# A change to a kernel

A Trainium2 kernel in Tile. Each change is traced through the code before it is run; then its result is given, and at the end why.

## The inputs

From the reference program:

~~~python
kernel_name = 'mk_adj_resnorm_d2_adj_256_a046ff'
def setup_inputs(seed: int = 0):
    np.random.seed(seed)
    _w = jnp.asarray
    def _rec_inputs():
        import jax
        import jax.numpy as jnp
        _gk = jax.random.key(seed)
        x = -0.0003929 + 0.9999 * jax.random.normal(jax.random.fold_in(_gk, 1), (16, 1024, 256), jnp.float32)
        _w = (1.0 + jnp.arange(1024, dtype=jnp.float32)) ** -0.5
        _w = _w / _w.mean()
        _pij = jnp.clip(0.03125 * _w[:, None] * _w[None, :], 0.0, 1.0)
        _a = jax.random.uniform(jax.random.fold_in(_gk, 2), (1024, 1024)) < _pij
        _a = jnp.logical_or(_a, jnp.swapaxes(_a, -1, -2))
        _a = jnp.logical_or(_a, jnp.eye(1024, dtype=bool))
        _af = _a.astype(jnp.float32)
        _af = _af * jax.random.uniform(jax.random.fold_in(_gk, 3), (1024, 1024), jnp.float32, 0.05, 1)
        adj = _af
        return x, adj
    x, adj = _rec_inputs()
    def _L0_gnn_setup():
        import jax, jax.numpy as jnp
        import numpy as np
        EPS = 1e-05
        def _batchnorm(x, gamma, beta):
            mu = jnp.mean(x, axis=0)
            var = jnp.var(x, axis=0)
            return (x - mu) * jax.lax.rsqrt(var + EPS) * gamma + beta
        key = jax.random.key(seed)
        ks = jax.random.split(key, 4)
        b, n, d, h, o = (32, 2048, 256, 512, 256)
        features = jax.random.normal(ks[0], (b, n, d), dtype=jnp.float32)
        A = jax.random.uniform(ks[1], (n, n), dtype=jnp.float32)
        lim1 = float(np.sqrt(6.0 / (d + h)))
        W1 = jax.random.uniform(ks[2], (h, d), minval=-lim1, maxval=lim1, dtype=jnp.float32)
        b1 = jnp.zeros((h,), jnp.float32)
        lim2 = float(np.sqrt(6.0 / (h + o)))
        W2 = jax.random.uniform(ks[3], (o, h), minval=-lim2, maxval=lim2, dtype=jnp.float32)
        b2 = jnp.zeros((o,), jnp.float32)
        g1 = jnp.ones((h,), jnp.float32)
        be1 = jnp.zeros((h,), jnp.float32)
        g2 = jnp.ones((o,), jnp.float32)
        be2 = jnp.zeros((o,), jnp.float32)
        return {'features': features, 'A': A, 'W1': W1, 'b1': b1, 'g1': g1, 'be1': be1, 'W2': W2, 'b2': b2, 'g2': g2, 'be2': be2}
    _L0_gnn_all = _L0_gnn_setup()
    _L0_gnn_in = {k: v for k, v in _L0_gnn_all.items() if k in ('W1', 'b1', 'g1', 'be1', 'W2', 'b2', 'g2', 'be2', )}
    del _L0_gnn_all
    def _L1_gnn_setup():
        import jax, jax.numpy as jnp
        import numpy as np
        HEADS = 4
        key = jax.random.key(seed)
        k1, k2, k3 = jax.random.split(key, 3)
        B, N, C = (16, 1024, 256)
        x = jax.random.normal(k1, (B, N, C), dtype=jnp.float32)
        para = jnp.ones((1, C, 32, 32), dtype=jnp.float32)
        adj = jax.random.normal(k2, (N, N), dtype=jnp.float32)
        kv_w = jax.random.normal(k3, (C, 2 * C), dtype=jnp.float32) * 0.02
        return {'x': x, 'para': para, 'adj': adj, 'kv_w': kv_w}
    _L1_gnn_all = _L1_gnn_setup()
    _L1_gnn_in = {k: v for k, v in _L1_gnn_all.items() if k in ('para', 'kv_w', )}
    del _L1_gnn_all
    return {
        "x": x,
        "adj": adj,
        "L0_gnn_W1": _L0_gnn_in["W1"],
        "L0_gnn_b1": _L0_gnn_in["b1"],
        "L0_gnn_g1": _L0_gnn_in["g1"],
        "L0_gnn_be1": _L0_gnn_in["be1"],
        "L0_gnn_W2": _L0_gnn_in["W2"],
        "L0_gnn_b2": _L0_gnn_in["b2"],
        "L0_gnn_g2": _L0_gnn_in["g2"],
        "L0_gnn_be2": _L0_gnn_in["be2"],
        "L1_gnn_para": _L1_gnn_in["para"],
        "L1_gnn_kv_w": _L1_gnn_in["kv_w"],
    }
~~~

## The kernel

This version passes the check below. Parts that the changes do not touch are left out, as marked.

~~~python
from contextlib import ExitStack
import concourse.bass as bass
import concourse.tile as tile
from concourse import mybir
from concourse.bass import ts
from concourse.masks import make_identity
from concourse._compat import with_exitstack
F32 = mybir.dt.float32
AF = mybir.ActivationFunctionType
OP = mybir.AluOpType
AX = mybir.AxisListType
PSUM = bass.MemoryType.PSUM
DRAM = bass.MemoryType.DRAM
P = 128
EPS = 1e-5
HEADS = 4
@with_exitstack
def gnn_norm_attention_kernel(
    ctx: ExitStack,
    tc: tile.TileContext,
    x: bass.AP,
    adj: bass.AP,
    W1: bass.AP,
    b1: bass.AP,
    g1: bass.AP,
    be1: bass.AP,
    W2: bass.AP,
    b2: bass.AP,
    g2: bass.AP,
    be2: bass.AP,
    para: bass.AP,
    kv_w: bass.AP,
    out: bass.AP,
):
    nc = tc.nc
    B, N, C = x.shape
    H = W1.shape[0]
    NT = N // P
    CT = C // P
    HT = H // P
    FB = 512
    NH = N // FB
    HD = C // HEADS
    scale = (1.0 + 1e-6) / (HD**0.5 + 1e-6)
    const = ctx.enter_context(tc.tile_pool(name="const", bufs=1))
    dram = ctx.enter_context(tc.tile_pool(name="dram", bufs=1, space=DRAM))
    ctx.enter_context(tc.manual_schedule())
    ident = const.tile([P, P], F32, name="ident")
    make_identity(nc, ident)
    ones = const.tile([P, 1], F32, name="ones")
    nc.vector.memset(ones, 1.0)
    mhalf = const.tile([P, NT], F32, name="mhalf")
    nc.vector.memset(mhalf, -0.5)
    def rsqrt(dst, src, add):
        n = src.shape[1]
        if add:
            nc.gpsimd.tensor_scalar(dst, src, add, None, op0=OP.add)
            src = dst
        nc.gpsimd.tensor_tensor(dst, src, mhalf[:, :n], OP.pow)
    def load_vec(src, n, name):
        t = const.tile([P, n], F32, name=name)
        with nc.allow_non_contiguous_dma(reason="a few hundred numbers"):
            nc.sync.dma_start(t, src.rearrange("(c p) -> p c", p=P))
        return t
    yT_all = dram.tile([B, P, CT, N], F32, name="yT")
    yT_dram = [yT_all[b] for b in range(B)]
    c_dram = [dram.tile([NT, P], F32, name=f"crow_d{b}") for b in range(B)]
    LDP = 2
    s2 = const.tile([P, CT], F32, name="s2")
    t2 = const.tile([P, CT], F32, name="t2")
# ... lines 71 to 91 left out
    with ExitStack() as l0:
        w0 = l0.enter_context(tc.tile_pool(name="w0", bufs=1))
        hp = l0.enter_context(tc.tile_pool(name="hp", bufs=9))
        W1T = w0.tile([P, CT, H], F32, name="W1T")
        W2T = w0.tile([P, HT, C], F32, name="W2T")
        st1 = w0.tile([P, HT, B * NH, 6], F32, name="st1")
        units = [(b, h) for b in range(B) for h in range(NH)]
        KEEP = 4
        h_dram = [dram.tile([P, HT, FB], F32, name=f"h{u}") for u in range(len(units) - KEEP)]
        hT = {}
        st2 = w0.tile([P, CT, B * NH, 6], F32, name="st2")
        aggT = []
        def bn_affine(st, c, g, be, bias, s, t, name):
            col = slice(c, c + 1)
            mv = w0.tile([P, 2], F32, name=f"mv_{name}{c}")
            nc.vector.bn_aggr(mv, st[:, c].rearrange("p k s -> p (k s)"))
            rs = w0.tile([P, 1], F32, name=f"rs_{name}{c}")
            rsqrt(rs, mv[:, 1:2], EPS)
            mu = w0.tile([P, 1], F32, name=f"mu_{name}{c}")
            nc.vector.tensor_add(mu, mv[:, 0:1], bias[:, col])
            nc.vector.tensor_sub(mu, bias[:, col], mu)
            nc.vector.tensor_mul(s[:, col], rs, g[:, col])
            nc.vector.scalar_tensor_tensor(t[:, col], mu, s[:, col], be[:, col], op0=OP.mult, op1=OP.add)
        s1 = w0.tile([P, HT], F32, name="s1")
        t1 = w0.tile([P, HT], F32, name="t1")
        with ExitStack() as ph1:
            ahp = ph1.enter_context(tc.tile_pool(name="ahp", bufs=1))
            xp = ph1.enter_context(tc.tile_pool(name="xp", bufs=2))
            tmp = ph1.enter_context(tc.tile_pool(name="tmp", bufs=1))
            aggp = ph1.enter_context(tc.tile_pool(name="aggp", bufs=2))
            ps = ph1.enter_context(tc.tile_pool(name="ps1", bufs=4, space=PSUM))
            adj_r = adj.rearrange("(c p) m -> p c m", p=P)
            A = []
            for i in range(0, NT, 2):
                t = hp.tile([P, 2, N], F32, tag="h", name=f"A{i}")
# ... lines 127 to 129 left out
            def load_x(b):
                if b < B:
                    xts[b] = xp.tile([P, NT, C], F32, tag="x", name=f"x{b}")
                    nc.sync.dma_start(xts[b], x[b].rearrange("(c p) d -> p c d", p=P))
            wn = xp.tile([P, HT * C + CT * H], F32, tag="x", name="wn")
# ... lines 135 to 142 left out
            AhT = ahp.tile([P, NT, N], F32, name="AhT")
            KB = FB // P
            row = w0.tile([P, NT], F32, name="row")
            col = w0.tile([P, NH, NT], F32, name="col")
            diag = w0.tile([P, NT], F32, name="diag")
            scr = w0.tile([P, P], F32, name="scr")
            junk = aggp.tile([P, CT, N], F32, tag="agg", name="junk")
            for h in range(NH):
# ... lines 151 to 161 left out
                for j in range(NT):
                    p = ps.tile([P, FB], F32, tag="ah"[j % 2], name="pat")
# ... lines 164 to 170 left out
            deg = w0.tile([P, NT], F32, name="deg")
# ... lines 172 to 174 left out
            dinv = w0.tile([P, NT], F32, name="dinv")
            rsqrt(dinv, deg, 0.0)
            def scale_half(h):
                p = ps.tile([P, FB], F32, tag="h", name="pdr")
                for k in range(KB):
                    i = h * KB + k
                    nc.tensor.transpose(p[:, ts(k, P)], dinv[:, i : i + 1].to_broadcast([P, P]), ident)
                for j in range(NT):
                    t = AhT[:, j, ts(h, FB)]
                    nc.vector.scalar_tensor_tensor(t, t, dinv[:, j : j + 1], p, op0=OP.mult, op1=OP.mult)
            for c in range(HT):
                p = ps.tile([P, FB], F32, tag="a", name="pw1")
# ... lines 187 to 189 left out
            for c in range(CT):
                p = ps.tile([P, FB], F32, tag="a", name="pw2")
# ... lines 192 to 196 left out
            KN = NT // 2
            bq = [[AhT[:, i * KN : (i + 1) * KN, ts(h, FB)] for h in range(NH)] for i in range(2)]
            T = ahp.tile([P, 3, KN, FB], F32, name="T")
            t3, t2_, t4 = (T[:, i] for i in range(3))
            sx = {}
            def sums_b():
                nc.vector.tensor_sub(t3, bq[1][1], bq[0][1])
                nc.vector.tensor_sub(bq[0][1], bq[0][1], bq[0][0])
                nc.vector.tensor_sub(t2_, bq[1][1], bq[0][1])
                nc.vector.tensor_sub(t4, bq[1][0], t2_)
            def blocks_x(b):
                return [[xts[b][:, i * KN : (i + 1) * KN, ts(c, P)] for i in range(2)] for c in range(CT)]
            def sums_x(b):
                if b < B:
                    (x00, x01), (x10, x11) = blocks_x(b)
                    t = xp.tile([P, 3, KN, P], F32, tag="s", name=f"sx{b}")
                    nc.gpsimd.tensor_sub(t[:, 0], x00, x10)
                    nc.gpsimd.tensor_add(x10, x10, x11)
                    nc.gpsimd.tensor_sub(t[:, 1], x10, x00)
                    nc.gpsimd.tensor_sub(t[:, 2], x01, t[:, 1])
                    sx[b] = t
            def aggregate(b):
                g = aggp.tile([P, CT, N], F32, tag="agg", name=f"agg{b}")
                aggT.append(g)
                out_q = [[g[:, c, ts(h, FB)] for h in range(NH)] for c in range(CT)]
                if b == 0:
                    for h in range(NH):
                        for c in range(CT):
                            p = ps.tile([P, FB], F32, tag="a", name="pa")
# ... lines 226 to 236 left out
                else:
# ... lines 238 to 241 left out
                    def product(n):
                        p = ps.tile([P, FB], F32, tag="a", name="pa")
                        for k in range(KN):
                            nc.tensor.matmul(p, xs[n][:, k, :], bs[n][:, k, :], start=(k == 0), stop=(k == KN - 1))
                        return p
                    u, v = (tmp.tile([P, FB], F32, tag=n, name=f"{n}{b}") for n in "uv")
                    yield from seven(product, u, v, out_q)
                load_x(b + 2)
            HH = H // 2
            wq = [[W1T[:, j, ts(i, HH)] for j in range(CT)] for i in range(2)]
            SW = w0.tile([P, 4, HH], F32, name="SW")
            def sums_w():
                nc.gpsimd.tensor_add(SW[:, 0], wq[1][0], wq[1][1])
                nc.gpsimd.tensor_sub(SW[:, 1], SW[:, 0], wq[0][0])
                nc.gpsimd.tensor_sub(SW[:, 2], wq[0][0], wq[1][0])
                nc.gpsimd.tensor_sub(SW[:, 3], wq[0][1], SW[:, 1])
            def hidden_blocks(b):
# ... lines 259 to 262 left out
                for u in unit:
                    hT[u] = hp.tile([P, HT, FB], F32, tag="h", name=f"hT{u}")
                nc.gpsimd.tensor_sub(b01, b11, b01)
                def half(f):
                    def product(n):
                        p = ps.tile([P, FB], F32, tag="h", name="ph")
                        nc.tensor.matmul(p, ws[n][:, ts(f, P)], bs[n], start=True, stop=True)
                        return p
                    def done(i, h):
                        nc.vector.bn_stats(st1[:, i * (HT // 2) + f, unit[h], :], out_q[i][h])
                    out_q = [[hT[unit[h]][:, i * (HT // 2) + f, :] for h in range(NH)] for i in range(2)]
                    u, v = (tmp.tile([P, FB], F32, tag=f"{n}{f}", name=f"{n}{f}_{b}") for n in "uv")
                    return seven(product, u, v, out_q, done)
                halves = [half(f) for f in range(HT // 2)]
                for k in range(7):
                    for g in halves:
                        next(g)
                    if k == 0:
                        nc.gpsimd.tensor_add(b00, b00, b01)
                    if k == 1:
                        nc.gpsimd.tensor_sub(b10, b10, b00)
                    if k == 3:
                        nc.gpsimd.tensor_sub(b01, b11, b00)
                    if k >= 5:
                        u = unit[k - 5]
                        if u < len(units) - KEEP:
                            nc.sync.dma_start(h_dram[u], hT.pop(u))
                    yield
            def hidden(b, h, f):
                p = ps.tile([P, FB], F32, tag="h", name="ph")
                for k in range(CT):
                    nc.tensor.matmul(
                        p,
                        W1T[:, k, ts(f, P)],
                        aggT[b][:, k, ts(h, FB)],
                        start=(k == 0),
                        stop=(k == CT - 1),
                    )
                return p
            sums_x(1)
            sums_w()
            for b in range(B):
                other = hidden_blocks(b - 1) if b > 0 else iter(())
                for k, _ in enumerate(aggregate(b)):
                    next(other, None)
                    if b > 0 and k == 3:
# ... lines 309 to 311 left out
            for f in range(HT):
                for h in range(NH):
                    u = (B - 1) * NH + h
                    if f == 0:
                        hT[u] = hp.tile([P, HT, FB], F32, tag="h", name=f"hT{u}")
# ... lines 317 to 320 left out
        right = lambda name, bufs: ctx.enter_context(tc.tile_pool(name=name, bufs=bufs, side="right"))
        keep = right("keep", 1)
        ldp = right("ldp", LDP)
        accp = right("accp", 2)
        RD = keep.tile([P, B * NT + 1, HEADS], F32, name="RD")
        ones32 = keep.tile([P, 32], F32, name="ones32")
        nc.gpsimd.memset(ones32, 1.0)
        kvw = keep.tile([P, CT, 2 * C], F32, name="kvw")
        para_sb = keep.tile([P, CT, N], F32, name="para_sb")
        adj_sb = keep.tile([P, NT, N], F32, name="adj_sb")
        yts, xrs = {}, {}
        def load_weights(k):
            if k == 1:
                nc.sync.dma_start(kvw, kv_w.rearrange("(c p) f -> p c f", p=P))
            if 1 <= k <= NT // 2:
                i = 2 * (k - 1)
                nc.sync.dma_start(
                    adj_sb[:, i : i + 2, :], adj[i * P : (i + 2) * P, :].rearrange("(c p) m -> p c m", p=P)
                )
            if k == NT // 2 + 1:
                nc.sync.dma_start(para_sb, para.rearrange("o (c p) h w -> p c (o h w)", p=P))
        def load(b, j):
            yts[b, j] = ldp.tile([P, CT, 2 * P], F32, tag="yt", name=f"yt{b}_{j}")
            xrs[b, j] = ldp.tile([P, 2, C], F32, tag="xr", name=f"xr{b}_{j}")
            fetch_rows(b, j)
        def fetch_rows(b, j):
            nc.sync.dma_start(yts[b, j], yT_dram[b][:, :, ts(j, 2 * P)])
            nc.sync.dma_start(xrs[b, j], x[b, ts(j, 2 * P), :].rearrange("(a p) c -> p a c", p=P))
        with ExitStack() as ph2:
            yp = ph2.enter_context(tc.tile_pool(name="yp", bufs=3))
            tmp = ph2.enter_context(tc.tile_pool(name="tmp2", bufs=2))
            ps = ph2.enter_context(tc.tile_pool(name="ps2", bufs=8, space=PSUM, reuse_waits="tile"))
            KF = HT // 2
            wq = [[W2T[:, j * KF : (j + 1) * KF, ts(i, P)] for j in range(2)] for i in range(CT)]
            SV = tmp.tile([P, 4, KF, P], F32, tag="SV", bufs=1, name="SV")
            nc.gpsimd.tensor_add(SV[:, 0], wq[1][0], wq[1][1])
            nc.gpsimd.tensor_sub(SV[:, 1], SV[:, 0], wq[0][0])
            nc.gpsimd.tensor_sub(SV[:, 2], wq[0][0], wq[1][0])
            nc.gpsimd.tensor_sub(SV[:, 3], wq[0][1], SV[:, 1])
            ws = {1: wq[0][0], 2: wq[0][1], 3: SV[:, 3], 4: wq[1][1], 5: SV[:, 0], 6: SV[:, 1], 7: SV[:, 2]}
            KB_ = KEEP // NH
            pairs = [list(range(B - KB_, B))] + [[b, b + 1] for b in range(0, B - KB_, 2)]
            def fetch(u):
                hT[u] = hp.tile([P, HT, FB], F32, tag="h", name=f"hL{u}")
                nc.sync.dma_start(hT[u], h_dram[u])
            def first(u, fs=range(HT)):
                for f in fs:
                    nc.scalar.activation(
                        hT[u][:, f, :], hT[u][:, f, :], AF.Relu, bias=t1[:, f : f + 1], scale=s1[:, f : f + 1]
                    )
            def second(b, final):
# ... lines 372 to 375 left out
                ys = [yp.tile([P, CT, FB], F32, tag="y", bufs=4, name=f"y{u}") for u in unit]
                def product(n):
                    p = ps.tile([P, FB], F32, tag="a", name="po")
                    for k in range(KF):
                        nc.tensor.matmul(p, ws[n][:, k, :], bs[n][:, k, :], start=(k == 0), stop=(k == KF - 1))
                    return p
                def done(c, h):
                    nc.vector.bn_stats(st2[:, c, b * NH + h, :], ys[h][:, c, :])
                    if final and (c, h) in ((1, 1), (0, 1)):
                        bn_affine(st2, c, g2t, be2t, b2t, s2, t2, "bn2")
                u, v = (tmp.tile([P, FB], F32, tag=n, name=f"{n}2_{b}") for n in "uv")
                out_q = [[ys[h][:, c, :] for h in range(NH)] for c in range(CT)]
                for k, _ in enumerate(seven(product, u, v, out_q, done)):
                    if k == 0:
                        nc.gpsimd.tensor_add(b00, b00, b01)
                    if k == 1:
                        nc.gpsimd.tensor_sub(b10, b10, b00)
                    if k == 3:
                        nc.gpsimd.tensor_sub(b01, b11, b00)
                    if k >= 5:
                        nc.sync.dma_start(yT_dram[b][:, :, ts(k - 5, FB)], ys[k - 5])
                        if k == 6:
                            for u_ in unit:
                                hT.pop(u_)
                    yield
            for fs in (range(KF), range(KF, HT)):
                for h in range(NH):
                    for b in pairs[0]:
                        first(b * NH + h, fs)
            for k, pair in enumerate(pairs):
                ahead = [b * NH + h for b in pairs[k + 1] for h in range(NH)] if k + 1 < len(pairs) else []
                for u in ahead:
                    fetch(u)
                load_weights(k)
                if not ahead:
                    for j in range(LDP):
                        load(0, j)
                    for j in range(LDP, NT // 2):
                        t = accp.tile([P, 2, FB], F32, tag="acc", name=f"first{j}")
                        yts[0, j] = t[:, 0, :].rearrange("p (c n) -> p c n", c=CT)
                        xrs[0, j] = t[:, 1, :].rearrange("p (a c) -> p a c", a=2)
                        fetch_rows(0, j)
                gens = [second(b, not ahead and b == pair[-1]) for b in pair]
                for n in range(7):
                    for g in gens:
                        next(g)
                    if 2 <= n and ahead:
                        first(ahead.pop(0))
    NP = HEADS // 2
    den_lo, den_hi = 1e-20, 1e30
    def ln_stats(sm, r, name):
        n = r.shape[1]
        mv = sm.tile([P, n, 2], F32, tag="mv", name=f"mv_{name}")
        for a in range(n):
            st = sm.tile([P, 6], F32, tag="st", bufs=2, name=f"st_{name}_{a}")
            nc.vector.bn_stats(st, r[:, a, :])
            nc.vector.bn_aggr(mv[:, a, :], st)
        rs = sm.tile([P, n], F32, tag="rs", name=f"rs_{name}")
        rsqrt(rs, mv[:, :, 1], EPS)
        return mv, rs
    def ln_apply(r, mv, rs):
        nc.vector.tensor_scalar(r, r, mv[:, 0, 0:1], rs, op0=OP.subtract, op1=OP.mult)
    def fast():
      with ExitStack() as fx:
        pool = lambda name, bufs, **k: fx.enter_context(tc.tile_pool(name=name, bufs=bufs, **k))
        x1p = pool("x1p", 11)
        x1Tp = pool("x1Tp", 1)
        crp = pool("crp", 1)
        wgp = pool("wgp", NT)
        kp = pool("kp", 2 * CT)
        qp = pool("qp", 2 * CT + 1)
        vp = pool("vp", 2)
        ep = pool("ep", 6)
        otp = pool("otp", 3)
        sm = pool("sm", 6)
        rp = pool("rp", 2)
        ps_s = pool("ps_s", 2, space=PSUM)
        ps_t = pool("ps_t", 4, space=PSUM)
        x1s, x1Ts, css, crows, mvs, wgs = {}, {}, {}, {}, {}, {}
        kTs, qTs, vs, S, E, ACC, O, OT, DT = {}, {}, {}, {}, {}, {}, {}, {}, {}
        pg, hcs = {}, {}
        def bn2(b, j):
            for c in range(CT):
                t = yts[b, j][:, c, :]
                nc.scalar.activation(t, t, AF.Identity, bias=t2[:, c : c + 1], scale=s2[:, c : c + 1])
        def begin(b):
            x1Ts[b] = x1Tp.tile([P, CT, N], F32, tag="x1T", name=f"x1T_{b}")
            css[b] = sm.tile([P, NT], F32, tag="cs", bufs=2, name=f"cs_{b}")
        def ln1_a(b, j):
            p = ps_t.tile([P, 2, C], F32, tag="t", name="py")
            for a in range(2):
                for c in range(CT):
                    nc.tensor.transpose(p[:, a, ts(c, P)], yts[b, j][:, c, ts(a, P)], ident)
            x1s[b, j] = x1p.tile([P, 2, C], F32, tag="x1", name=f"x1_{b}_{j}")
            nc.vector.tensor_add(x1s[b, j], p, xrs[b, j])
            mvs[b, j] = ln_stats(sm, x1s[b, j], f"a{b}_{j}")
        def ln1_b(b, j):
            mv, rs = mvs.pop((b, j))
            for a in range(2):
                r = x1s[b, j][:, a, :]
                nc.vector.scalar_tensor_tensor(
                    r,
                    r,
                    mv[:, a, 0:1],
                    rs[:, a : a + 1].to_broadcast([P, C]),
                    op0=OP.subtract,
                    op1=OP.mult,
                    accum_out=css[b][:, 2 * j + a : 2 * j + a + 1],
                )
        def x1_t(b, j):
            p = ps_t.tile([P, CT, 2 * P], F32, tag="t", name="px")
            for a in range(2):
                for c in range(CT):
                    nc.tensor.transpose(p[:, c, ts(a, P)], x1s[b, j][:, a, ts(c, P)], ident)
            nc.scalar.copy(x1Ts[b][:, :, ts(j, 2 * P)], p)
        def means(b):
            nc.vector.tensor_scalar_mul(css[b], css[b], 1.0 / C)
            hcs[b] = sm.tile([P, NT], F32, tag="hcs", bufs=2, name=f"hcs_{b}")
            nc.vector.tensor_scalar_mul(hcs[b], css[b], 0.5)
        def crow(b):
            crows[b] = crp.tile([P, N], F32, tag="crow", name=f"crow_{b}")
            if b == 0:
                for h in range(NH):
                    p = ps_t.tile([P, FB], F32, tag="t", name="pc")
                    for k in range(FB // P):
                        j = h * (FB // P) + k
                        nc.tensor.transpose(p[:, ts(k, P)], css[b][:, j : j + 1].to_broadcast([P, P]), ident)
                    nc.scalar.copy(crows[b][:, ts(h, FB)], p)
                return
            p = ps_t.tile([P, FB], F32, tag="t", name="pc")
            nc.tensor.transpose(p[:NT, :P], css[b], ident)
            t = crows[b][:NT, :P]
            nc.scalar.copy(t, p[:NT, :P])
            nc.sync.dma_start(c_dram[b], t)
            nc.sync.dma_start(crows[b], c_dram[b].rearrange("j p -> (j p)").partition_broadcast(P))
        def wg_a(b, i):
            t = wgp.tile([P, N], F32, tag="wg", name=f"wg_{b}_{i}")
            wgs[b, i] = t
            if i % 2:
                nc.scalar.activation(t, crows[b], AF.Tanh, bias=hcs[b][:, i : i + 1], scale=-0.5)
                ti = t.bitcast(mybir.dt.int32)
                nc.vector.tensor_scalar(ti, ti, -(2**31), None, op0=OP.bitwise_or)
            else:
                nc.scalar.activation(t, crows[b], AF.Abs, bias=css[b][:, i : i + 1], scale=-1.0)
                nc.scalar.activation(t, t, AF.Tanh, scale=-0.5)
        def wg_b(b, i):
            t = wgs[b, i]
            nc.vector.scalar_tensor_tensor(t, t, 1.0, adj_sb[:, i, :], op0=OP.add, op1=OP.mult)
        def keys(b, c, h):
            if h == 0:
                kTs[b, c] = kp.tile([P, N], F32, tag="kT", name=f"kT_{b}_{c}")
            p = ps_t.tile([P, FB], F32, tag="t", name="pk")
            for k in range(CT):
                nc.tensor.matmul(
                    p, kvw[:, k, ts(c, P)], x1Ts[b][:, k, ts(h, FB)], start=(k == 0), stop=(k == CT - 1)
                )
            (nc.vector.tensor_copy if b == 0 else nc.scalar.copy)(kTs[b, c][:, ts(h, FB)], p)
        def values(b, j):
            if j == 0:
                vs[b] = vp.tile([P, NT, C], F32, tag="v", name=f"v_{b}")
            p = ps_t.tile([P, FB], F32, tag="t", name="pv")
# ... lines 537 to 546 left out
        def graph(b, m):
            h, c, k = m // (CT * NT), m // NT % CT, m % NT
            if k == 0:
                pg[b] = ps_t.tile([P, FB], F32, tag="t", name="pg")
            nc.tensor.matmul(
                pg[b], x1s[b, k // 2][:, k % 2, ts(c, P)], wgs[b, k][:, ts(h, FB)], start=(k == 0), stop=(k == NT - 1)
            )
            if k == NT - 1:
                queries(b, c, h, pg[b])
        def queries(b, c, h, p):
            qs = qTs[b, c, h] = qp.tile([P, FB], F32, tag="qT", name=f"qT_{b}_{c}_{h}")
            nc.vector.tensor_mul(qs, p, para_sb[:, c, ts(h, FB)])
            nc.vector.tensor_scalar(qs, qs, 0.0, scale, op0=OP.max, op1=OP.mult)
        def step(g):
            b, s = divmod(g, NS)
            hf, pair, cp = s // (NP * NT // 2), s // (NT // 2) % NP, s % (NT // 2)
            return b, hf, pair, cp
        def scores(g):
            b, hf, pair, cp = step(g)
            for a in range(2):
                cb = 2 * cp + a
                t = ps_s.tile([P, 2, FB], F32, tag="s", name=f"s{g}_{a}")
# ... lines 569 to 578 left out
        def exps(g):
            for a in range(2):
                E[g, a] = ep.tile([P, 2, FB], F32, tag="e", name=f"e{g}_{a}")
                nc.scalar.activation(E[g, a], S.pop((g, a)), AF.Exp)
        def sums(g):
            b, hf, pair, cp = step(g)
            if cp == 0:
                ACC[b, hf, pair] = accp.tile([P, 2, FB], F32, tag="acc", name=f"acc{g}")
                nc.vector.tensor_add(ACC[b, hf, pair], E[g, 0], E[g, 1])
            else:
                for a in range(2):
                    nc.vector.tensor_add(ACC[b, hf, pair], ACC[b, hf, pair], E[g, a])
        def attend(g):
            b, hf, pair, cp = step(g)
            if cp == 0:
                O[b, hf, pair] = [ps_t.tile([P, FB], F32, tag="t", name=f"o{g}_{r}") for r in range(2)]
# ... lines 595 to 606 left out
            if cp == NT // 2 - 1:
                t = otp.tile([P, FB], F32, tag=f"ot{pair}", bufs=2 - pair, name=f"ot{g}")
# ... lines 609 to 612 left out
        def dens(b, hf):
            p = ps_t.tile([P, FB], F32, tag="t", name="pd")
            for pair in range(NP):
                acc = ACC.pop((b, hf, pair))
                for h in range(2):
                    k = 32 * (2 * pair + h)
                    nc.tensor.matmul(p[k : k + 32, :], ones32, acc[:, h, :], start=True, stop=True)
            DT[b, hf] = otp.tile([P, FB], F32, tag="dt", bufs=1, name=f"dt{b}_{hf}")
            nc.scalar.copy(DT[b, hf], p)
        R = {}
        KB = FB // P
        def recips(b, hf):
            p = ps_t.tile([P, KB, P], F32, tag="t", name="pr")
            for k in range(KB):
                nc.tensor.transpose(p[:, k, :], DT[b, hf][:, ts(k, P)], ident)
            i = b * NT + hf * KB
            nc.vector.reciprocal(
                RD[:, i : i + KB, :], p.rearrange("p k (h r) -> p k h r", r=32)[:, :, :, 0]
            )
        def finish_a(b, j):
            hf, k = divmod(2 * j, KB)
            p = ps_t.tile([P, 2, C], F32, tag="t", name="pf")
# ... lines 635 to 638 left out
            r = pool_r[0].tile([P, 2, C], F32, tag=pool_r[1], name=f"r_{b}_{j}")
# ... lines 640 to 647 left out
            nm = sm.tile([P, 2], F32, tag="nm", name=f"nm_{b}_{j}")
# ... lines 649 to 652 left out
            R[b, j] = (r, rs, nm)
        def finish_b(b, j):
            r, rs, nm = R.pop((b, j))
            for a in range(2):
                nc.scalar.activation(
                    r[:, a, :], r[:, a, :], AF.Identity, bias=nm[:, a : a + 1], scale=rs[:, a : a + 1]
                )
            nc.sync.dma_start(out[b, ts(j, 2 * P), :].rearrange("(a p) c -> p a c", p=P), r)
        last = (B - 1) * NT
        def range_so_far():
            flat = RD[:, :last, :].rearrange("p a h -> p (a h)")
            for k, op in enumerate((OP.max, OP.max, OP.min, OP.min)):
                if k % 2 == 0:
                    nc.vector.tensor_reduce(RD[:, B * NT, k : k + 1], flat, AX.X, op)
                else:
                    nc.vector.tensor_copy(RD[:, B * NT, k : k + 1], RD[:, B * NT, k - 1 : k])
        badi = []
        def range_all():
            flat = RD[:, last:, :].rearrange("p a h -> p (a h)")
            mm = sm.tile([P, 4], F32, tag="mm", bufs=1, name="mm")
            nc.vector.tensor_reduce(mm[:, 0:1], flat, AX.X, OP.max)
            nc.vector.tensor_reduce(mm[:, 1:2], flat, AX.X, OP.min)
            nc.vector.tensor_scalar(mm[:, 2:3], mm[:, 0:1], 1.0 / den_lo, None, op0=OP.is_le)
            nc.vector.tensor_scalar(mm[:, 3:4], mm[:, 1:2], 1.0 / den_hi, None, op0=OP.is_ge)
            pf = ps_t.tile([P, FB], F32, tag="t", name="pflag")
            nc.tensor.matmul(pf[:1, :2], ones, mm[:, 2:4], start=True, stop=True)
            bad = sm.tile([1, 2], F32, tag="bad", bufs=1, name="bad")
            nc.vector.tensor_scalar(bad, pf[:1, :2], -1.0, float(P), op0=OP.mult, op1=OP.add)
            badi.append(keep.tile([1, 1], mybir.dt.int32, name="badi"))
            nc.vector.tensor_add(badi[0], bad[:, 0:1], bad[:, 1:2])
        NS = NT // 2 * NP * NH
        NC = NS // 2
        at = {}
        def put(w, t, f, *a):
            at.setdefault(w * NC + t, []).append((f, a))
        WG = (2, 2, 2, 2)
        KV = (3, 3, 2)
        QG = (4, 7, 7, 7, 7)
        for b in range(B):
            for hf in range(NH):
                t = (hf + 1) * (NC // NH)
                put(b, t, dens, b, hf)
                put(b, t + 1, recips, b, hf)
                for k in range(KB // 2):
                    put(b, t + 1 + k, finish_a, b, hf * (KB // 2) + k)
                    late = NC - t - 2 - k if b == B - 1 and hf == 0 else 0
                    put(b, t + 2 + k + late, finish_b, b, hf * (KB // 2) + k)
            if b == 0:
                continue
            put(b - 2, 2, begin, b)
            for j in range(NT // 2):
                put(b - 2, j, load, b, j)
                put(b - 2, j + 1, bn2, b, j)
                put(b - 2, j + 2, ln1_a, b, j)
                put(b - 2, j + 3, ln1_b, b, j)
                put(b - 2, j + 4, x1_t, b, j)
            put(b - 2, NC - 2, means, b)
            put(b - 2, NC - 1, crow, b)
            i = 0
            for t, n in enumerate(WG):
                for i in range(i, i + n):
                    put(b - 1, t, wg_a, b, i)
                    put(b - 1, t, wg_b, b, i)
                i += 1
            kv = [(keys, (b, c, h)) for c in range(CT) for h in range(NH)]
            kv += [(values, (b, j)) for j in range(0, NT, 2)]
            for t, n in enumerate(KV):
                for _ in range(n):
                    f, a = kv.pop(0)
                    put(b - 1, t, f, *a)
            m = 0
            for t, n in enumerate(QG):
                for m in range(m, m + n):
                    put(b - 1, NC - len(QG) + t, graph, b, m)
                m += 1
        put(B - 1, 4, range_so_far)
        put(B - 1, NC + 1, range_all)
        nsteps = B * NS
        order = (dens, recips, finish_a, finish_b, x1_t, ln1_a, ln1_b, means, load, crow)
        rank = {f: k for k, f in enumerate(order)}
        short = (dens, recips, finish_a, x1_t, ln1_a, crow)
        long = (keys, values, graph)
        def spread(few, many):
            res, done = [], 0
            for k, fa in enumerate(few):
                upto = len(many) * (k + 1) // (len(few) + 1)
                res += many[done:upto] + [fa]
                done = upto
            return res + many[done:]
        def arrange(pieces):
            first = [fa for fa in pieces if fa[0] is dens]
            gate = [fa for fa in pieces if fa[0] in (wg_a, wg_b)]
            many = [fa for fa in pieces if fa[0] in long]
            first += [fa for fa in pieces if fa[0] is bn2]
            few = [fa for fa in pieces if fa not in first + gate + many]
            few.sort(key=lambda fa: rank.get(fa[0], len(rank)))
            few_pe = [fa for fa in few if fa[0] in short]
            order = spread(many, few_pe) if len(many) < len(few_pe) else spread(few_pe, many)
            if few_pe and many and order[0][0] in long:
                order.remove(few_pe[0])
                order.insert(0, few_pe[0])
            for fa in few:
                if fa[0] not in short:
                    at_ = 0
                    for k, o in enumerate(order):
                        if o[0] in rank and rank[o[0]] <= rank.get(fa[0], len(rank)):
                            at_ = k + 1
                    order.insert(at_, fa)
            pairs = [gate[k : k + 2] for k in range(0, len(gate), 2)]
            res = spread(order, pairs) if order else pairs
            flat = []
            for o in res:
                flat += o if isinstance(o, list) else [o]
            return first + flat
        def ln1_b0(j):
            mv, rs = mvs.pop((0, j))
            nm = sm.tile([P, 2], F32, tag="nm", name=f"nm_a{j}")
            for a in range(2):
                nc.gpsimd.tensor_scalar(
                    nm[:, a : a + 1], mv[:, a, 0:1], rs[:, a : a + 1], -1.0, op0=OP.mult, op1=OP.mult
                )
            for a in range(2):
                r = x1s[0, j][:, a, :]
                i = 2 * j + a
                nc.scalar.activation(
                    r, r, AF.Identity, bias=nm[:, a : a + 1], scale=rs[:, a : a + 1], accum_out=css[0][:, i : i + 1]
                )
        def gate0(i):
            wg_a(0, i)
            wg_b(0, i)
        PG0 = []
        def graph0(k):
            if k == 0:
                PG0.extend(ps_s.tile([P, 2, FB], F32, tag="s", name=f"pg0_{h}") for h in range(NH))
            for h in range(NH):
                for c in range(CT):
                    nc.tensor.matmul(
                        PG0[h][:, c, :],
                        x1s[0, k // 2][:, k % 2, ts(c, P)],
                        wgs[0, k][:, ts(h, FB)],
                        start=(k == 0),
# ... lines 794 to 797 left out
                    for c in range(CT):
                        queries(0, c, h, PG0[h][:, c, :])
        begin(0)
        for f in (bn2, ln1_a):
            for j in range(NT // 2):
                f(0, j)
        ln1_b0(0)
        ln1_b0(1)
        x1_t(0, 0)
        x1_t(0, 1)
        ln1_b0(2)
        ln1_b0(3)
        for c in range(CT):
            keys(0, c, 0)
        x1_t(0, 2)
        x1_t(0, 3)
        means(0)
        crow(0)
        gate0(0)
        for c in range(CT):
# ... lines 818 to 824 left out
        def opening(s):
            k = s + NC
            if 0 <= k < NC:
                for i in range(3 + 2 * k, min(5 + 2 * k, NT)):
                    gate0(i)
                graph0(k)
        NK = NT // 2
        for t in range(min(at) // 2, max(max(at) // 2, nsteps // NK - 1) + 1):
            g = NK * t
            now = [p for s in (2 * t, 2 * t + 1) for p in [(opening, (s,))] + arrange(at.get(s, []))]
            behind = max((k + 1 for k, fa in enumerate(now) if fa[0] in short), default=0)
            for k in range(len(now) + 1):
                if k == behind and 0 <= g < nsteps:
# ... lines 838 to 856 left out
    def general(b):
      with ExitStack() as gx:
        one = gx.enter_context(tc.tile_pool(name="one", bufs=1))
        two = gx.enter_context(tc.tile_pool(name="two", bufs=2))
        sm = gx.enter_context(tc.tile_pool(name="smg", bufs=2))
        ps_s = gx.enter_context(tc.tile_pool(name="gs", bufs=1, space=PSUM))
        ps_t = gx.enter_context(tc.tile_pool(name="gt", bufs=2, space=PSUM))
        ps_o = gx.enter_context(tc.tile_pool(name="go", bufs=1, space=PSUM))
        yt = one.tile([P, CT, N], F32, name="g_yt")
        nc.sync.dma_start(yt, yT_all[bass.ds(b, 1)].rearrange("o p c n -> p (o c) n"))
        x1 = one.tile([P, NT, C], F32, name="g_x1")
        nc.sync.dma_start(x1, x[bass.ds(b, 1)].rearrange("o (c p) d -> p (o c) d", p=P))
        x1T = one.tile([P, CT, N], F32, name="g_x1T")
        cs = one.tile([P, NT], F32, name="g_cs")
        for c in range(CT):
            nc.vector.tensor_scalar(
                yt[:, c, :], yt[:, c, :], s2[:, c : c + 1], t2[:, c : c + 1], op0=OP.mult, op1=OP.add
            )
        for j in range(NT):
            r = x1[:, j, :]
            p = ps_t.tile([P, FB], F32, tag="t", name="g_py")
            for c in range(CT):
                nc.tensor.transpose(p[:, ts(c, P)], yt[:, c, ts(j, P)], ident)
            nc.vector.tensor_add(r, p[:, :C], r)
            ln_apply(r, *ln_stats(sm, r.unsqueeze(1), f"g{j}"))
            nc.vector.tensor_reduce(cs[:, j : j + 1], r, AX.X, OP.add)
            p = ps_t.tile([P, FB], F32, tag="t", name="g_px")
            for c in range(CT):
                nc.tensor.transpose(p[:, ts(c, P)], r[:, ts(c, P)], ident)
            nc.scalar.copy(x1T[:, :, ts(j, P)], p[:, :C].rearrange("p (c n) -> p c n", c=CT))
        nc.vector.tensor_scalar_mul(cs, cs, 1.0 / C)
        crow = one.tile([P, N], F32, name="g_crow")
        for j in range(NT):
            p = ps_t.tile([P, FB], F32, tag="t", name="g_pc")
            nc.tensor.transpose(p[:, :P], cs[:, j : j + 1].to_broadcast([P, P]), ident)
            nc.scalar.copy(crow[:, ts(j, P)], p[:, :P])
        wg = one.tile([P, NT, N], F32, name="g_wg")
        for i in range(NT):
            t = wg[:, i, :]
            nc.scalar.activation(t, crow, AF.Abs, bias=cs[:, i : i + 1], scale=-1.0)
            nc.scalar.activation(t, t, AF.Tanh, scale=-0.5)
            nc.vector.scalar_tensor_tensor(t, t, 1.0, adj_sb[:, i, :], op0=OP.add, op1=OP.mult)
        kT = one.tile([P, CT, N], F32, name="g_kT")
        qT = one.tile([P, CT, N], F32, name="g_qT")
        v = one.tile([P, NT, C], F32, name="g_v")
        for c in range(CT):
            for h in range(NH):
                p = ps_t.tile([P, FB], F32, tag="t", name="g_pk")
# ... lines 905 to 909 left out
                p = ps_t.tile([P, FB], F32, tag="t", name="g_pg")
                for k in range(NT):
                    nc.tensor.matmul(
                        p, x1[:, k, ts(c, P)], wg[:, k, ts(h, FB)], start=(k == 0), stop=(k == NT - 1)
                    )
                qs = qT[:, c, ts(h, FB)]
                nc.vector.tensor_mul(qs, p, para_sb[:, c, ts(h, FB)])
                nc.vector.tensor_scalar(qs, qs, 0.0, scale, op0=OP.max, op1=OP.mult)
        for j in range(NT):
            p = ps_t.tile([P, FB], F32, tag="t", name="g_pv")
# ... lines 920 to 922 left out
        for i in range(NT):
            o = ps_o.tile([P, C], F32, tag="o", name="g_o")
            den = sm.tile([P, HEADS], F32, tag="den", name="g_den")
            for h in range(HEADS):
                p0 = (h % 2) * HD
                s = ps_s.tile([P, N], F32, tag="s", name="g_s")
# ... lines 929 to 936 left out
                nm = sm.tile([P, 1], F32, tag="nm", name="g_nm")
                nc.vector.reduce_max(nm, s, AX.X, negate=True)
                e = two.tile([P, N], F32, tag="e", name="g_e")
                nc.scalar.activation(e, s, AF.Exp, bias=nm, scale=1.0, accum_out=den[:, h : h + 1])
                et = two.tile([P, N], F32, tag="et", name="g_et")
                for m in range(NH):
                    p = ps_t.tile([P, FB], F32, tag="t", name="g_pe")
# ... lines 944 to 951 left out
            r = two.tile([P, C], F32, tag="r", name="g_r")
# ... lines 953 to 961 left out
_INS = [
# ... lines 963 to 975 left out
_OUTS = [((16, 1024, 256), "float32")]
def kernel(**inputs):
# ... lines 978 to 984 left out
    for name in _INS:
        a = _np.ascontiguousarray(inputs[name])
        arrays[f"in_{name}_dram"] = a
        args.append(
            nc.dram_tensor(f"in_{name}_dram", a.shape, _mybir.dt.from_np(a.dtype), kind="ExternalInput").ap()
        )
    for i, (shape, dtype) in enumerate(_OUTS):
        dt = _mybir.dt.from_np(_np.dtype(dtype))
        args.append(nc.dram_tensor(f"out_{i}_dram", shape, dt, kind="ExternalOutput").ap())
# ... lines 994 to 999 left out
~~~

## The check

Each version is built for the chip and then run in the instruction-level simulator with its race detector on. The run must end, and the outputs must be finite and agree with the reference within bounds. A version can fail by a data race, a semaphore race, a deadlock, NaN or inf, wrong values, a read of memory that it has not written, or a refusal by the build. The simulator fills memory that was never written with NaN and refuses most reads of bytes that still belong to an earlier tile. Tile gives a tile its slot at its first write; tiles of one tag take their slots in the order in which the code first writes them, while other ready work may be reordered; a deadlock over slots is found when the kernel is built.

## Change 1, to the kernel above

~~~diff
--- before.py
+++ after.py
@@ -62,8 +62,12 @@
         with nc.allow_non_contiguous_dma(reason="a few hundred numbers"):
             nc.sync.dma_start(t, src.rearrange("(c p) -> p c", p=P))
         return t
-    yT_all = dram.tile([B, P, CT, N], F32, name="yT")
-    yT_dram = [yT_all[b] for b in range(B)]
+    yT_all = dram.tile([B, NT, C, P], F32, name="yT")
+    y_chunk = [[yT_all[b][:, ts(c, P), :].rearrange("i p n -> p i n") for c in range(CT)] for b in range(B)]
+    Q = 32
+    NQ = P // Q
+    y_blk = [yT_all[b].rearrange("i (d e) (q n) -> q e (i d) n", e=Q, q=NQ) for b in range(B)]
+    st2_dram = dram.tile([2, C], F32, name="st2_d")
     c_dram = [dram.tile([NT, P], F32, name=f"crow_d{b}") for b in range(B)]
     LDP = 2
     s2 = const.tile([P, CT], F32, name="s2")
@@ -324,6 +328,7 @@
         accp = right("accp", 2)
         RD = keep.tile([P, B * NT + 1, HEADS], F32, name="RD")
         ones32 = keep.tile([P, 32], F32, name="ones32")
+        stq = keep.tile([P, 2, C // Q], F32, name="stq")
         nc.gpsimd.memset(ones32, 1.0)
         kvw = keep.tile([P, CT, 2 * C], F32, name="kvw")
         para_sb = keep.tile([P, CT, N], F32, name="para_sb")
@@ -340,11 +345,22 @@
             if k == NT // 2 + 1:
                 nc.sync.dma_start(para_sb, para.rearrange("o (c p) h w -> p c (o h w)", p=P))
         def load(b, j):
-            yts[b, j] = ldp.tile([P, CT, 2 * P], F32, tag="yt", name=f"yt{b}_{j}")
+            shape = [P, CT, 2 * P] if b == 0 else [P, 2, C]
+            yts[b, j] = ldp.tile(shape, F32, tag="yt", name=f"yt{b}_{j}")
             xrs[b, j] = ldp.tile([P, 2, C], F32, tag="xr", name=f"xr{b}_{j}")
             fetch_rows(b, j)
         def fetch_rows(b, j):
-            nc.sync.dma_start(yts[b, j], yT_dram[b][:, :, ts(j, 2 * P)])
+            if b == 0:
+                for c in range(CT):
+                    nc.sync.dma_start(
+                        yts[b, j][:, c, :].rearrange("p (a n) -> p a n", n=P), y_chunk[b][c][:, ts(j, 2), :]
+                    )
+            else:
+                for q in range(NQ):
+                    nc.sync.dma_start(
+                        yts[b, j][q * Q : (q + 1) * Q].rearrange("p a (d n) -> p (a d) n", n=Q),
+                        y_blk[b][q][:, ts(j, 2 * C // Q), :],
+                    )
             nc.sync.dma_start(xrs[b, j], x[b, ts(j, 2 * P), :].rearrange("(a p) c -> p a c", p=P))
         with ExitStack() as ph2:
             yp = ph2.enter_context(tc.tile_pool(name="yp", bufs=3))
@@ -393,7 +409,11 @@
                     if k == 3:
                         nc.gpsimd.tensor_sub(b01, b11, b00)
                     if k >= 5:
-                        nc.sync.dma_start(yT_dram[b][:, :, ts(k - 5, FB)], ys[k - 5])
+                        for c in range(CT):
+                            nc.sync.dma_start(
+                                y_chunk[b][c][:, ts(k - 5, FB // P), :],
+                                ys[k - 5][:, c, :].rearrange("p (i n) -> p i n", n=P),
+                            )
                         if k == 6:
                             for u_ in unit:
                                 hT.pop(u_)
@@ -447,7 +467,7 @@
         vp = pool("vp", 2)
         ep = pool("ep", 6)
         otp = pool("otp", 3)
-        sm = pool("sm", 6)
+        sm = pool("sm", 5)
         rp = pool("rp", 2)
         ps_s = pool("ps_s", 2, space=PSUM)
         ps_t = pool("ps_t", 4, space=PSUM)
@@ -458,16 +478,34 @@
             for c in range(CT):
                 t = yts[b, j][:, c, :]
                 nc.scalar.activation(t, t, AF.Identity, bias=t2[:, c : c + 1], scale=s2[:, c : c + 1])
+        def constants_q():
+            with nc.allow_non_contiguous_dma(reason="a few hundred numbers"):
+                for k, t in enumerate((s2, t2)):
+                    nc.sync.dma_start(st2_dram[k].rearrange("(k p) -> p k", p=P), t)
+                for q in range(NQ):
+                    nc.sync.dma_start(
+                        stq[q * Q : (q + 1) * Q], st2_dram.rearrange("s (d e) -> e s d", e=Q)
+                    )
+        def bn2_q(b, j):
+            y = yts[b, j].rearrange("p a (d n) -> p a d n", n=Q)
+            for k, op in enumerate((OP.mult, OP.add)):
+                sc = stq[:, k, :].unsqueeze(1).unsqueeze(3).to_broadcast([P, 2, C // Q, Q])
+                nc.gpsimd.tensor_tensor(y, y, sc, op)
+        def rows(b, j):
+            x1s[b, j] = x1p.tile([P, 2, C], F32, tag="x1", name=f"x1_{b}_{j}")
+            nc.vector.transpose(x1s[b, j].rearrange("p a c -> p (a c)"), yts[b, j].rearrange("p a c -> p (a c)"))
+            nc.gpsimd.tensor_add(x1s[b, j], x1s[b, j], xrs[b, j])
         def begin(b):
             x1Ts[b] = x1Tp.tile([P, CT, N], F32, tag="x1T", name=f"x1T_{b}")
             css[b] = sm.tile([P, NT], F32, tag="cs", bufs=2, name=f"cs_{b}")
         def ln1_a(b, j):
-            p = ps_t.tile([P, 2, C], F32, tag="t", name="py")
-            for a in range(2):
-                for c in range(CT):
-                    nc.tensor.transpose(p[:, a, ts(c, P)], yts[b, j][:, c, ts(a, P)], ident)
-            x1s[b, j] = x1p.tile([P, 2, C], F32, tag="x1", name=f"x1_{b}_{j}")
-            nc.vector.tensor_add(x1s[b, j], p, xrs[b, j])
+            if b == 0:
+                p = ps_t.tile([P, 2, C], F32, tag="t", name="py")
+                for a in range(2):
+                    for c in range(CT):
+                        nc.tensor.transpose(p[:, a, ts(c, P)], yts[b, j][:, c, ts(a, P)], ident)
+                x1s[b, j] = x1p.tile([P, 2, C], F32, tag="x1", name=f"x1_{b}_{j}")
+                nc.vector.tensor_add(x1s[b, j], p, xrs[b, j])
             mvs[b, j] = ln_stats(sm, x1s[b, j], f"a{b}_{j}")
         def ln1_b(b, j):
             mv, rs = mvs.pop((b, j))
@@ -702,7 +740,8 @@
             put(b - 2, 2, begin, b)
             for j in range(NT // 2):
                 put(b - 2, j, load, b, j)
-                put(b - 2, j + 1, bn2, b, j)
+                put(b - 2, j + 1, bn2_q, b, j)
+                put(b - 2, j + 2, rows, b, j)
                 put(b - 2, j + 2, ln1_a, b, j)
                 put(b - 2, j + 3, ln1_b, b, j)
                 put(b - 2, j + 4, x1_t, b, j)
@@ -728,9 +767,9 @@
         put(B - 1, 4, range_so_far)
         put(B - 1, NC + 1, range_all)
         nsteps = B * NS
-        order = (dens, recips, finish_a, finish_b, x1_t, ln1_a, ln1_b, means, load, crow)
+        order = (dens, recips, finish_a, rows, finish_b, x1_t, ln1_b, ln1_a, means, load, crow)
         rank = {f: k for k, f in enumerate(order)}
-        short = (dens, recips, finish_a, x1_t, ln1_a, crow)
+        short = (dens, recips, finish_a, x1_t, crow)
         long = (keys, values, graph)
         def spread(few, many):
             res, done = [], 0
@@ -743,7 +782,7 @@
             first = [fa for fa in pieces if fa[0] is dens]
             gate = [fa for fa in pieces if fa[0] in (wg_a, wg_b)]
             many = [fa for fa in pieces if fa[0] in long]
-            first += [fa for fa in pieces if fa[0] is bn2]
+            first += [fa for fa in pieces if fa[0] is bn2_q]
             few = [fa for fa in pieces if fa not in first + gate + many]
             few.sort(key=lambda fa: rank.get(fa[0], len(rank)))
             few_pe = [fa for fa in few if fa[0] in short]
@@ -798,6 +837,7 @@
                     for c in range(CT):
                         queries(0, c, h, PG0[h][:, c, :])
         begin(0)
+        constants_q()
         for f in (bn2, ln1_a):
             for j in range(NT // 2):
                 f(0, j)
@@ -863,7 +903,11 @@
         ps_t = gx.enter_context(tc.tile_pool(name="gt", bufs=2, space=PSUM))
         ps_o = gx.enter_context(tc.tile_pool(name="go", bufs=1, space=PSUM))
         yt = one.tile([P, CT, N], F32, name="g_yt")
-        nc.sync.dma_start(yt, yT_all[bass.ds(b, 1)].rearrange("o p c n -> p (o c) n"))
+        for c in range(CT):
+            nc.sync.dma_start(
+                yt[:, c, :].rearrange("p (i n) -> p i n", n=P),
+                yT_all[bass.ds(b, 1), :, ts(c, P), :].rearrange("o i p n -> p (o i) n"),
+            )
         x1 = one.tile([P, NT, C], F32, name="g_x1")
         nc.sync.dma_start(x1, x[bass.ds(b, 1)].rearrange("o (c p) d -> p (o c) d", p=P))
         x1T = one.tile([P, CT, N], F32, name="g_x1T")
~~~

### Trace

1. The hunks, in order.
 - DRAM: `yT_all` becomes [16, 8, 256, 128]. New views are `y_chunk` and `y_blk`, and the new DRAM tile is `st2_dram` [2, 256]. `yT_dram` is gone.
 - `keep` gains `stq` [128, 2, 8].
 - `load` and `fetch_rows`: b == 0 is read through `y_chunk`, other b through `y_blk` with four DMAs.
 - `second`: two stores per half go through `y_chunk`.
 - `sm` goes from 6 to 5 bufs (tags mv, rs, nm).
 - New pieces are `constants_q`, `bn2_q` and `rows`. `ln1_a` keeps its PE transpose and PSUM tile only for b == 0.
 - Schedule: `bn2_q` sits at slot j+1 and `rows` at j+2. `order`, `short` and the `first +=` line in `arrange` are edited.
 - `constants_q()` is called after `begin(0)`.
 - `general` loads `yt` with two DMAs.

2. Store side. `y_chunk[b][c]` is [128 p, 8 i, 128 n], element (i, c*128+p, n). At k=5, `ts(0, 4)` covers chunks 0..3 and takes `ys[0][:, c, :]` viewed as [128, 4, 128]. At k=6, `ts(1, 4)` covers 4..7. With c = 0, 1 this covers all of `yT_all[b]`, and the data are the same as those of the old whole store at the same k. Every byte read later is written here.

3. Load for b == 0. `y_chunk[0][c][:, ts(j, 2), :]` lands in `yts[:, c, a*128+n]`, which is row (2j+a)*128+n. `bn2` indexes `[:, c, :]` and the b == 0 arm of `ln1_a` indexes `[:, c, ts(a, P)]`, the old layout. For j = 2, 3, `yts` is a view of an `accp` tile of shape [128, 2, 256], and the same slice applies.

4. Load for b ≥ 1. In `"i (d e) (q n) -> q e (i d) n"` the strides are i 32768 and d 4096 with 8 d, so (i d) merges into 64 steps of 4096. `ts(j, 16)` at j=0 gives i=0,1; at j=3 it gives 48..63, so i=6,7. The destination `"p a (d n) -> p (a d) n"` merges as a=256=8*32. The partition q*32+e thus holds, at (a, d*32+n), channel d*32+e of row (2j+a)*128+q*32+n. The innermost run is 32 floats, contiguous on both sides, and the destination's partition is its dim 0.

5. Does the block transpose yield rows? `nc.vector.transpose` takes [128, 512] to [128, 512]. The Trainium skill's VectorE page says that this engine transposes 32×32 blocks independently and not the whole square. Block (q, a*8+d) then gives partition q*32+n, column a*256+d*32+e: row q*32+n, channel d*32+e. That is the layout that `xrs` has from `"(a p) c -> p a c"`, and the one `ln_stats` and `x1_t` use. Both sides are SBUF F32, so values should be right.

6. The constants. `st2_dram[k]` as `"(k p) -> p k"` puts channel c*128+p from `s2[p, c]`. It is read back as `"s (d e) -> e s d"`, with s=256=8*32 merging into 16 steps, once for each q. So `stq[q*32+e, k, d]` is channel d*32+e, matching step 4. The `sc` view is [128, 2, 8, 32] with zero steps on a and n. That is three free dims, the most that a 3-D operand pattern carries. `tensor_tensor` on GpSimd has only SBUF operands. Multiply runs before add because k=0 is `OP.mult`.

7. Who writes `s2`, `t2` and `stq` first? `bn_affine(st2, ...)` in `second` writes `s2` and `t2` before `fast` begins. `constants_q()` is traced before the main loop, whose first `bn2_q(1, 0)` is at slot -7. The store to `st2_dram` and its read share a DRAM tile, the same pattern as `c_dram[b]`, written and then read through another view. The DMA page says that DMAs need a completion semaphore between such a pair; Tile supplies dependencies on tiles, so this closes only through that tracking. The 4-byte runs are under `allow_non_contiguous_dma`.

8. Slots of `yt` and `xr`, 2 each. At slot t the calls are load(t), bn2_q(t-1) and rows(t-2). load(2) must follow rows(0), which is now the last reader of both. In `order`, `rows` has rank 3 and `load` rank 9. `few` is inserted in rank order, each after the last entry of no greater rank, so load follows rows. Batch 1's first load reuses tiles whose last readers, `ln1_a(0, 0)` and `ln1_a(0, 1)`, were already traced. No cycle forms.

9. Same-slot order. rows(j) and ln1_a(j) are both at j+2: rank 3 against 7. ln1_b(j) is at j+3, x1_t(j) at j+4. At slot 6, ln1_b(3) has rank 6 and means rank 8. bn2_q(t-1) is placed in `first`, one slot after its load and one before its rows. With `few_pe` empty at slot 3, `spread([], many)` simply returns `many`.

10. x1 slots, 11. NS=16, NC=8. In window w, rows(w+2, j) allocates at slots 2..5. At slot 5 the live tiles are x1(w) 4, x1(w+1) 4 and x1(w+2) 3, which is 11; the twelfth needs x1(w, 0) free. finish_a(w, 0) is at slot 5 with rank 2, before rows. Does it hold the last read? Its lines are partly left out. The old `ln1_a` allocated at the same slot after finish_a, so rows demands nothing earlier than finish_a's release. At slot 2, finish_a(w-1, 3) likewise precedes rows(w+2, 0), with at most 10 live.

11. `sm` at 5. The opening runs `ln1_a(0, 0..3)` before `ln1_b0(0)`: four mv and four rs, which fit. In steady state, mv is held from slot j+2 to j+3, with ln1_b(j-1) now ahead of ln1_a(j). R holds at most two rs and nm, also for the last batch, where two finish_b are delayed to slot NC and no later ln1 exists. Five suffices.

12. PSUM. For b ≥ 1, `py` vanishes, so tag t sees fewer tiles. Taking `ln1_a` out of `short` only moves `behind`. The printed transients release inside their piece, so at most two O tiles, one `pg` and one transient are needed.

13. Space in `fast`, with 32-byte rounding. Left without sm: x1 22528, x1T 8192, crow 4096, wg 32768, kT 16384, qT 10240, v 16384, e 24576, ot and dt 8192, r 4096, in all 147456. sm: 736 (was 832). Right: RD 2080, ones32 128, stq 64, kvw 4096, para 8192, adj 32768, badi 32, ldp 8192, accp 8192, in all 63744. Printed const with the six vectors is about 832. The sum is 212768 against about 212,800. Some const lines are left out, but the change is +64 for stq and -96 for sm, so the total falls by 32 from a version that fits.

14. `general`. `yT_all[ds(b,1), :, ts(c, P), :]` to `"p (o i) n"` has o of size 1 and a mergeable stride, giving [128, 8, 128] into `yt[:, c, :]`. Column i*128+n is the row, as before.

15. Engine neighbours in `rows`: the VectorE transpose writes x1, GpSimd adds `xrs`, VectorE bn_stats reads. Each is a tracked tile dependency going forward in code order. All operands start at partition 0, so the rule on two inputs in different quadrants is not touched.

16. Weighing. No fault was found. The riskiest new access is the blocked read through `y_blk` followed by the 32×32 transpose, closed by `"i (d e) (q n) -> q e (i d) n"` matching step 5. Remaining risk lies in the tracking of overlaps between `y_chunk` writes and `y_blk` reads, and in the builder accepting the broadcast operand. The forecast is a pass.

Verdict before the run: it passes the check (chance of passing: 83 in 100).

### Result

The version passed the check. It also gave the right result on a Trainium2 chip.

## Why change 1 passed

A near version deadlocked:

~~~text
DeadlockException: Deadlock detected!
Tile x1_2_3_4020 (needed by I-4021, InstStreamTranspose from kernel.py::491) is waiting for a slot of tag 'x1' of pool 'x1p' (bufs=11); all of that tag's slots are held by x1_0_0_3255, x1_0_1_3272, x1_0_2_3289, x1_0_3_3306, x1_1_0_3477, x1_1_1_3507, x1_1_2_3537, x1_1_3_3562, x1_2_0_3686, x1_2_1_3834, x1_2_2_3880.
Tile px_4069 (needed by I-4070, InstMatmult from kernel.py::522) is waiting for a slot of tag 't' of pool 'ps_t' (bufs=4); all of that tag's slots are held by pf_4043, pg_3887, pg_4030, pr_4034.
If the tiles on a line above must be live at the same time, raise bufs= for their tag or give some of them another tag.
[cut]
~~~

From that version to this one (the hunks that bear on the fault; 4 others are left out):

~~~diff
--- before.py
+++ after.py
@@ -735,7 +740,7 @@
             put(b - 2, 2, begin, b)
             for j in range(NT // 2):
-                put(b - 2, j - 1, load, b, j)
-                put(b - 2, j, bn2_q, b, j)
-                put(b - 2, j + 1, rows, b, j)
+                put(b - 2, j, load, b, j)
+                put(b - 2, j + 1, bn2_q, b, j)
+                put(b - 2, j + 2, rows, b, j)
                 put(b - 2, j + 2, ln1_a, b, j)
                 put(b - 2, j + 3, ln1_b, b, j)
@@ -763,5 +768,5 @@
         put(B - 1, NC + 1, range_all)
         nsteps = B * NS
-        order = (dens, recips, finish_a, finish_b, x1_t, ln1_a, ln1_b, rows, means, load, crow)
+        order = (dens, recips, finish_a, rows, finish_b, x1_t, ln1_b, ln1_a, means, load, crow)
         rank = {f: k for k, f in enumerate(order)}
         short = (dens, recips, finish_a, x1_t, crow)
~~~

The tightest place is tag `x1`, `bufs=11`. In window w, `rows(w+2, j)` takes a tile at slot j+2. By slot 5 eleven are live: four of batch w, four of w+1, three of w+2. The twelfth, j=3, needs x1(w, 0) back. `NC` is 8 and `t` is 4, so `put(b, t + 1 + k, finish_a, ...)` puts finish_a(w, 0) at slot 5. `put(b - 2, j + 2, rows, b, j)` meets it in that slot, and `order = (dens, recips, finish_a, rows, ...)` writes finish_a first.

The near version had `put(b - 2, j + 1, rows, b, j)`: rows(2, 3) came at slot 4, one slot before the release. Its message lists exactly these holders, x1_0_0 to x1_0_3, x1_1_0 to x1_1_3 and x1_2_0 to x1_2_2, with `x1_2_3` waiting at the InstStreamTranspose. The `px` line is likely a consequence: its `pr` and `pg` holders have VectorE readers, likely queued behind that transpose; the readers of `pf` are not printed.

The rule, from the code and the message: tiles of one tag are first written in code order, and under `tc.manual_schedule()` each engine also issues its instructions in the order written, so a tile's first write must stand after the release it needs where that release comes from an instruction on the same engine. The earlier kernel was protected because `ln1_a` allocated x1 at j+2, behind `finish_a` in `order`.

The trace in hindsight. Step 10 decided it: it counted eleven live tiles at slot 5 and placed finish_a(w, 0) ahead of rows in that slot, an order that the near version lacked, its rows(2, 3) being one slot earlier. One clause is false: step 12 says that taking `ln1_a` out of `short` only moves `behind`, but `few_pe` in `arrange` is also filtered by `short`, so `ln1_a` is now inserted by rank and the remaining pieces are spread differently; this did no harm here. Step 10 leaned on left-out lines of `finish_a` for the last read of x1; the build settles that this release comes in time. Step 12 leaned on `attend`, partly left out, and step 13 on unprinted const lines. The pass also settles the doubts left in steps 6 and 16, that the builder accepts the broadcast operand and that the `y_chunk` writes and `y_blk` reads give right values.

To carry over. When a tile's allocation moves to a new piece of a hand-made schedule, count the live tiles of its tag at each slot and check that the piece freeing the needed one is written earlier, in an earlier slot or by rank in the same slot.
